# A change to a kernel

A Trainium2 kernel in Tile. Each change is traced through the code before it is run; then its result is given, and at the end why.

## The inputs

From the reference program:

~~~python
kernel_name = 'mk_conv_preact_d2_conv_nchw16_601811'
def setup_inputs(seed: int = 0):
    np.random.seed(seed)
    _w = jnp.asarray
    def _rec_inputs():
        import jax
        import jax.numpy as jnp
        _gk = jax.random.key(seed)
        x = -0.0003929 + 0.9999 * jax.random.normal(jax.random.fold_in(_gk, 1), (16, 16, 256, 256), jnp.float32)
        return x
    x = _rec_inputs()
    def _L0_conv_setup():
        import jax, jax.numpy as jnp
        import numpy as np
        K_SIZE = 3
        PAD = K_SIZE // 2
        def _diag_L(n, k):
            half = k // 2
            d = np.zeros(n, dtype=np.float32)
            d[:half] = 1.0
            d[n - half:] = 1.0
            if 2 * half < k:
                d[half] = 1.0
            return d
        def _circular_pad(w, H, W, k, p):
            w = jnp.roll(jnp.pad(jnp.flip(w, -1), ((0, 0), (0, 0), (0, 0), (0, W - k))), -p, axis=-1)
            w = jnp.roll(jnp.pad(jnp.flip(w, -2), ((0, 0), (0, 0), (0, H - k), (0, 0))), -p, axis=-2)
            return w
        key = jax.random.key(seed)
        kx, kw = jax.random.split(key)
        x = jax.random.normal(kx, (16, 16, 256, 256), dtype=jnp.float32)
        weight = jax.random.normal(kw, (16, 16, 3, 3), dtype=jnp.float32) * (2.0 / (16 * 9)) ** 0.5
        return {'x': x, 'weight': weight}
    _L0_conv_all = _L0_conv_setup()
    _L0_conv_in = {k: v for k, v in _L0_conv_all.items() if k in ('weight', )}
    del _L0_conv_all
    def _L1_conv_setup():
        import jax, jax.numpy as jnp
        import numpy as np
        TWO_PI = 2.0 * np.pi
        def _fftfreq(n, d):
            k = (jnp.arange(n) + n // 2) % n - n // 2
            return k.astype(jnp.float32) / (n * d)
        key = jax.random.key(seed)
        ks = jax.random.split(key, 7)
        B, Cin, Cout, Ny, Nx, M1, M2 = (16, 16, 16, 256, 256, 4, 4)
        scale = 1.0 / (Cin * Cout)
        def crand(k, shape):
            kr, ki = jax.random.split(k)
            return (scale * jax.random.uniform(kr, shape) + 1j * scale * jax.random.uniform(ki, shape)).astype(jnp.complex64)
        x = jax.random.normal(ks[0], (B, Cin, Ny, Nx), dtype=jnp.float32)
        ty = jnp.arange(Ny, dtype=jnp.float32).reshape(1, Ny)
        tx = jnp.arange(Nx, dtype=jnp.float32).reshape(1, Nx)
        weights_pole1 = crand(ks[1], (Cin, Cout, M1))
        weights_pole2 = crand(ks[2], (Cin, Cout, M2))
        weights_residue = crand(ks[3], (Cin, Cout, M1, M2))
        return {'x': x, 'ty': ty, 'tx': tx, 'weights_pole1': weights_pole1, 'weights_pole2': weights_pole2, 'weights_residue': weights_residue}
    _L1_conv_all = _L1_conv_setup()
    _L1_conv_in = {k: v for k, v in _L1_conv_all.items() if k in ('ty', 'tx', 'weights_pole1', 'weights_pole2', 'weights_residue', )}
    del _L1_conv_all
    return {
        "x": x,
        "L0_conv_weight": _L0_conv_in["weight"],
        "L1_conv_ty": _L1_conv_in["ty"],
        "L1_conv_tx": _L1_conv_in["tx"],
        "L1_conv_weights_pole1": _L1_conv_in["weights_pole1"],
        "L1_conv_weights_pole2": _L1_conv_in["weights_pole2"],
        "L1_conv_weights_residue": _L1_conv_in["weights_residue"],
    }
~~~

## The kernel

This version passes the check below. Parts that the changes do not touch are left out, as marked.

~~~python
from contextlib import ExitStack
import numpy as np
import concourse.bass as bass
import concourse.tile as tile
from concourse import mybir
from concourse._compat import with_exitstack
FP = mybir.dt.float32
AF = mybir.ActivationFunctionType
ALU = mybir.AluOpType
AX = mybir.AxisListType
PSUM = bass.MemoryType.PSUM
DRAM = bass.MemoryType.DRAM
B = 16
C = 16
N = 256
P = 128
PI = float(np.pi)
@with_exitstack
def conv_then_laplace_kernel(ctx: ExitStack, tc: tile.TileContext, a: dict, out: bass.AP):
    nc = tc.nc
    x = a["x"]
    cp = ctx.enter_context(tc.tile_pool(name="const", bufs=1))
    dp = ctx.enter_context(tc.tile_pool(name="scratch", bufs=1, space=DRAM))
    def load_consts():
        for t, src in later_loads:
            nc.sync.dma_start(out=t, in_=src)
    later_loads = []
    def const(name, shape, home=cp):
        t = home.tile(shape, FP, name=name, tag=name)
        later_loads.append((t, a[name]))
        return t
    cols = const("cols", [P, 24])
    proj = cp.tile([P, 2, B, 16, 2], FP, name="proj", tag="proj")
    def pitched(name, rows, row, *split):
        t = dp.tile([P, rows * (row + 256) + 1024], FP, name=name, tag=name)
        t = t[:, 0 : rows * (row + 256)].rearrange("p (r n) -> p r n", r=rows)[:, :, 0:row]
        return t.rearrange("p r (i j n) -> p r i j n", i=split[0], j=split[1]) if split else t
    vD = []
    for b in range(B // 4):
        t = dp.tile([P, C, 8 * N + 256], FP, name=f"vD{b}", tag=f"vD{b}")
        vD.append(t[:, :, 0 : 8 * N].rearrange("p c (b h x) -> p c b h x", b=4, h=2))
    aD = pitched("aD", 2 * C, N * B)
    yD = pitched("yD", 2 * C, N * B, 4, 4)
    cD = dp.tile([P, 4, 8, N], FP, name="cD", tag="cD")
    hD = dp.tile([7, 2, 16, C * C * 4], FP, name="hD", tag="hD")
    eD = [dp.tile([n, P, C, 2, P], FP, name=f"eD{n}", tag=f"eD{n}") for n in (2, 1)]
    def omega(o, k, d):
        nc.vector.tensor_scalar(o, k, d, 2.0 * PI, ALU.mult, ALU.mult)
    step = cp.tile([P, 2, 2], FP, name="step", tag="step")
    rd = cp.tile([P, 2], FP, name="rd", tag="rd")
    later_loads.append((step[:, 0], a["ty"][:, 0:2].to_broadcast([P, 2])))
    later_loads.append((step[:, 1], a["tx"][:, 0:2].to_broadcast([P, 2])))
    def inverse_steps():
        nc.vector.tensor_tensor(rd, step[:, :, 1], step[:, :, 0], ALU.subtract)
        nc.vector.tensor_scalar(rd, rd, float(N), None, ALU.mult)
        nc.vector.reciprocal(rd, rd)
    ptab = ExitStack()
    tp = ptab.enter_context(tc.tile_pool(name="tables", bufs=1))
    kmask = const("kmask", [P, C], tp)
    fold2 = const("fold2", [P, 2, 64], tp)
    vmr = tp.tile([P, 2, B, C], FP, name="vmr", tag="vmr")
    tabE = tp.tile([P, C + 1, P], FP, name="tabE", tag="tabE")
    tabO = tp.tile([P, C + 1, P], FP, name="tabO", tag="tabO")
    hB = tp.tile([P, 2, C, P], FP, name="hB", tag="hB")
    coef = [tp.tile([P, C, 4, 4, 2], FP, name=f"coef{j}", tag=f"coef{j}") for j in range(2)]
    later_loads.append((tabE[:, 0], a["trig"][:, 0]))
    later_loads.append((tabO[:, C], a["trig"][:, 1]))
    p1 = ExitStack()
    wp = p1.enter_context(tc.tile_pool(name="conv_w", bufs=1))
    xp = p1.enter_context(tc.tile_pool(name="xt", bufs=5))
    vp = p1.enter_context(tc.tile_pool(name="v_pair", bufs=3))
    fp = p1.enter_context(tc.tile_pool(name="v_far", bufs=2))
    jp = p1.enter_context(tc.tile_pool(name="junk", bufs=1))
    sp = p1.enter_context(tc.tile_pool(name="stats", bufs=2))
    sw = p1.enter_context(tc.tile_pool(name="setup", bufs=1))
    pc = p1.enter_context(tc.tile_pool(name="p_conv", bufs=6, space=PSUM))
    pst = p1.enter_context(tc.tile_pool(name="p_stat", bufs=1, space=PSUM))
    psu = p1.enter_context(tc.tile_pool(name="p_setup", bufs=1, space=PSUM))
    p1.enter_context(tc.manual_schedule())
    PARTS = range(0, 19, 2)
    def load_part(t, b, h, i, j):
        nc.sync.dma_start(
            out=t[:, i:j].rearrange("p (n r) x -> p n (r x)", r=2),
            in_=x[b][:, 8 * h + i // 2 : 8 * h + j // 2, 0 : 2 * (N + 2)],
        )
    def load_x(b, h):
        t = xp.tile([P, 18, N + 2], FP, name="xt", tag="xt")
        for i, j in zip(PARTS, PARTS[1:]):
            load_part(t, b, h, i, j)
        return t
    halves = {0: [load_x(0, 0), load_x(0, 1)]}
    def load1(name, shape, pool=wp):
        t = pool.tile(shape, FP, name=name, tag=name)
        nc.sync.dma_start(out=t, in_=a[name])
        return t
# ... lines 96 to 103 left out
    ones = tp.tile([P, P], FP, name="ones", tag="ones")
    nc.vector.memset(ones, 1.0)
    tiny = wp.tile([P, 8], FP, name="tiny", tag="tiny")
    nc.vector.memset(tiny, 1e-5)
    wsum = wp.tile([P, 2, 4, 32], FP, name="wsum", tag="xe")[:, 0]
    taps = wp.tile([P, 8], FP, name="taps", tag="taps")
    def sum_taps():
        nc.vector.tensor_reduce(wsum[:, 0], wband.rearrange("p h t m -> p m (h t)"), AX.X, ALU.add)
        nc.vector.tensor_scalar(wsum[:, 0], wsum[:, 0], 0.25, None, ALU.mult)
        for c in range(1, 4):
            nc.vector.tensor_copy(wsum[:, c], wsum[:, 0])
        ps = pst.tile([P, 512], FP, name="ps_stat", tag="ps_stat")
        nc.tensor.matmul(
            ps[:, 0:8], lhsT=wsum.rearrange("p c m -> p (c m)"), rhs=own, start=True, stop=True
        )
        nc.vector.tensor_scalar(taps, ps[:, 0:8], 16.0, None, ALU.mult)
    def newton(sd, var, tmp):
        st3 = nc.vector.scalar_tensor_tensor
        nc.vector.reciprocal(tmp, sd)
        st3(tmp, tmp, 0.5, var, ALU.mult, ALU.mult)
        st3(sd, sd, 0.5, tmp, ALU.mult, ALU.add)
    def x_stats(b):
        st = sp.tile([P, C, 6], FP, name="xst", tag="xst")
        def moments(j):
            r0 = 1 + 2 * (j % 8)
            nc.vector.bn_stats(st[:, j, :], halves[b][j // 8][:, r0 : r0 + 2, 1 : N + 1])
# ... lines 130 to 133 left out
        q = sp.tile([P, 80], FP, name="xq", tag="xq")
# ... lines 135 to 139 left out
        each = wp.tile([P, 2, P], FP, name="xe", tag="xe")
        st3 = nc.vector.scalar_tensor_tensor
        def gather():
            nc.vector.bn_aggr(both, st)
            for j in range(2):
                st3(each[:, j], pick, both[:, j : j + 1], pick, ALU.mult, ALU.mult)
        yield 16, gather
        ps = []
        def spread():
            ps.append(pst.tile([P, 512], FP, name="ps_stat", tag="ps_stat"))
            nc.tensor.matmul(
                ps[0][:, 0:N],
                lhsT=ones,
                rhs=each.rearrange("p s k -> p (s k)"),
                start=True,
                stop=True,
            )
        yield 13, spread
        def variances():
            z = ps[0][:, 0:N].rearrange("p (s g m) -> p s g m", s=2, g=8)
            d, dd = (each[:, j].rearrange("p (g m) -> p g m", g=8) for j in range(2))
            nc.vector.tensor_reduce(sm.rearrange("p (s g) -> p s g", s=2), z, AX.X, ALU.add)
            total = mu.unsqueeze(2).to_broadcast([P, 8, 16])
            st3(d, total, -1 / 16, z[:, 0], ALU.mult, ALU.add)
            st3(dd, d, 1.0, d, ALU.mult, ALU.mult)
            nc.vector.tensor_reduce(ss, dd, AX.X, ALU.add)
            st3(ss, ss, 1.0, sm[:, 8:16], ALU.mult, ALU.add)
            st3(var, ss, 1 / 16, tiny, ALU.mult, ALU.add)
        yield 11, variances
        yield 8, lambda: nc.scalar.activation(sd, var, AF.Sqrt)
        wc = sp.tile([P, 2, 3, 32], FP, name="wc", tag="wc")
# ... lines 171 to 188 left out
    sums = tp.tile([P, B, 12], FP, name="sums", tag="sums")
    shift = tp.tile([P, B], FP, name="shift", tag="shift")
    shift2 = tp.tile([P, B], FP, name="shift2", tag="shift2")
    def mirror(g, b, u, pair, hi):
        both, lo = pair[:, :, :, 0], pair[:, :, :, 1]
        nc.vector.scalar_tensor_tensor(
            both, lo, 1.0, hi, ALU.mult, ALU.add, accum_out=sums[:, b, u : u + 1]
        )
        nc.gpsimd.tensor_tensor(lo, lo, hi, ALU.subtract)
        folded.extend((g + 7 + k, b, u, pair, *divmod(k, 2)) for k in range(4))
        squared.append((g + 5, lambda: square(both, 4 + 2 * u, b, bias=shift2[:, b : b + 1])))
        squared.append((g + 7, lambda: square(lo, 5 + 2 * u, b)))
    def square(t, col, b, **by):
        junk = jp.tile([P, 4, N], FP, name="junk", tag="junk")
        nc.scalar.activation(
            junk,
            t.rearrange("p r j x -> p (r j) x"),
            AF.Square,
            accum_out=sums[:, b, col : col + 1],
            **by,
        )
    def conv(g):
        for c in range(4):
            for r in range(4):
# ... lines 213 to 217 left out
                if n == 0 and c == 0:
                    acc[r] = pc.tile([P, 2, N], FP, name="ps_conv", tag="ps_conv")
# ... lines 220 to 228 left out
        for r in (0, 1) if g % 6 == 5 else (2, 3) if g % 6 == 2 else ():
# ... lines 230 to 233 left out
            if r == 0:
                pair = vp.tile([P, 2, 2, 2, N], FP, name="pair", tag="pair")
                acc["v", 0] = pair, pair[:, :, :, 1]
            elif r == 2:
                far = fp.tile([P, 2, 2, N], FP, name="far", tag="far")
# ... lines 239 to 254 left out
    vs = tp.tile([P, 5, B], FP, name="vs", tag="vs")
    vrhs = tp.tile([P, 2, B, C], FP, name="vrhs", tag="vrhs")
    def v_stats(b0, b1, bank):
        bs, nb = slice(b0, b1), b1 - b0
        n = 16.0 * 512
        v2, d, mean, mu, e = (vs[:, j, bs] for j in range(5))
        tt, ts, st = (
            nc.vector.tensor_tensor,
            nc.vector.tensor_scalar,
            nc.vector.scalar_tensor_tensor,
        )
        nc.vector.tensor_reduce(mean, sums[:, bs, 0:4], AX.X, ALU.add)
        nc.vector.tensor_reduce(v2, sums[:, bs, 4:12], AX.X, ALU.add)
        ts(mean, mean, 1 / n, None, ALU.mult)
        tt(d, mean, shift[:, bs], ALU.add)
        tt(d, d, d, ALU.mult)
        st(v2, v2, 0.5 / n, d, ALU.mult, ALU.subtract)
        yield
        ps = bank()[:, 0:nb]
        nc.tensor.matmul(ps, lhsT=g128, rhs=mean, start=True, stop=True)
        yield
        nc.vector.tensor_copy(mu, ps)
        tt(d, mean, mu, ALU.subtract)
        tt(d, d, d, ALU.mult)
        tt(e, v2, d, ALU.add)
        r = vrhs[:, :, bs]
        shape = [P, nb, C]
        for j, z in enumerate((mean, e)):
            tt(
                r[:, j],
                m16.unsqueeze(1).to_broadcast(shape),
                z.unsqueeze(2).to_broadcast(shape),
                ALU.mult,
            )
        yield
        ps = bank()[:, 0 : 2 * nb * C]
        nc.tensor.matmul(
            ps, lhsT=ones, rhs=r.rearrange("p s b c -> p s (b c)"), start=True, stop=True
        )
        yield
        pm, pv = (
            ps[:, nb * C * j : nb * C * (j + 1)].rearrange("p (b c) -> p b c", b=nb)
            for j in range(2)
        )
        var, sd = r[:, 0], r[:, 1]
        ts(var, pv, 1e-5, None, ALU.add)
        nc.scalar.activation(sd, var, AF.Sqrt)
        ts(vmr[:, 1, bs], pm, -4.0, None, ALU.mult)
        yield
        newton(sd, var, vmr[:, 0, bs])
        nc.vector.reciprocal(vmr[:, 0, bs], sd)
    def make_poles():
        pz = sw.tile([P, 6 * 32, 16], FP, name="s_pz", tag="s_h")
# ... lines 308 to 312 left out
        top = sw.tile([P, 2], FP, name="s_top", tag="s_top")
# ... lines 314 to 335 left out
        rows = hD.rearrange("c s a n -> (c s) a n")
# ... lines 337 to 341 left out
    def make_hat(side):
        hatT = wp.tile([P, 6 * N], FP, name="hatT", tag="hatT")
        hatT = hatT[:, 0 : 2 * N].rearrange("p (j e t) -> p j e t", j=2, e=2)
        nc.sync.dma_start(out=hatT, in_=a[f"hatT{side}"])
        om = sw.tile([P, 3], FP, name="s_kcol", tag="s_kcol")
# ... lines 347 to 350 left out
        for half in range(2):
            five = sw.tile([P, 6, n], FP, name="s_h", tag="s_h")
            pr, npi, m, sq, nb = tiles = [five[:, j] for j in range(5)]
            g, b2 = (sw.tile([P, n], FP, name=t, tag=t) for t in ("s_den0", "s_den1"))
# ... lines 355 to 395 left out
            for eo in range(2):
                hv = to[eo].rearrange("p i (m r) -> p i m r", r=2)[:, 8 * half : 8 * half + 8]
                for ri, parts in enumerate(((pr, sq), (npi, nb))):
                    def mm(ps, eo=eo, parts=parts):
                        for j, src in enumerate(parts):
                            nc.tensor.matmul(
                                ps, lhsT=hatT[:, j, eo], rhs=src, start=j == 0, stop=j == 1
                            )
                    def evict(ps, o=hv[:, :, :, ri]):
                        nc.scalar.copy(o, ps.rearrange("p (i m) -> p i m", i=8))
                    jobs.append((mm, evict, left))
            while left[0]:
                yield
    def make_coef():
        rs = sw.tile([P, C, 4, 2], FP, name="s_rs", tag="s_rs")
# ... lines 411 to 413 left out
        u = sw.tile([P, 4, C, 4], FP, name="s_u", tag="s_u")
# ... lines 415 to 428 left out
    def make_c():
        space = wp.tile([P, 6 * N], FP, name="s_space", tag="hatT")
# ... lines 431 to 453 left out
        nm1 = sw.tile([P, 1], FP, name="s_nm1", tag="s_nm1")
# ... lines 455 to 463 left out
        parts = sw.tile([P, 6, 2 * N], FP, name="s_parts", tag="s_h")
        for k0 in range(0, C, 2):
# ... lines 466 to 468 left out
            den = sw.tile([P, 2, N], FP, name="s_cden", tag=f"s_den{at}")
# ... lines 470 to 509 left out
            for i0 in range(0, 4, 2):
                def mm(ps, i0=i0, num=num, w=w):
                    ps = ps.rearrange("p (i n) -> p i n", i=2)
                    for ii in range(2):
                        for odd in range(2):
                            halves_of = num[:, odd].rearrange("p (h n) -> p h n", h=2)
                            for st in range(2):
# ... lines 517 to 523 left out
                                )
                def evict(ps, i0=i0, c4=c4, k0=k0):
                    c = c4[:, i0 : i0 + 2]
                    ps = ps.rearrange("p (i n) -> p i n", i=2)
                    nc.scalar.copy(c, ps)
                    for odd in range(2):
                        rows = slice(64 * odd + 32, 64 * odd + 64)
                        nc.scalar.copy(c[rows, :, 0:N:P], ps[rows, :, P::-P])
                    if i0:
                        nc.sync.dma_start(out=cD[:, :, k0 // 2], in_=c4)
# ... lines 534 to 536 left out
    def chain(*gens):
        for gen in gens:
            yield from gen
# ... lines 540 to 552 left out
    def run_jobs(g, banks):
        for bank in banks:
            if jobs:
                mm, evict, left = jobs.pop(0)
                ps = bank.tile([P, 512], FP, name="ps_setup", tag=tags[bank])
                mm(ps)
                evicted.append((g + 1, lambda ps=ps, evict=evict: evict(ps), left))
        while evicted and evicted[0][0] <= g:
            _, evict, left = evicted.pop(0)
            evict()
            left[0] -= 1
    tags = {psu: "ps_setup", pst: "ps_stat"}
    slots = {11: (psu,), 3: (psu, pst), 19: (psu, pst)}
    early = v_stats(0, B - 4, lambda: pst.tile([P, 512], FP, name="ps_stat", tag="ps_stat"))
    for g in range(24 * B + 3):
        conv(g)
        past = g - 24 * (B - 4)
        if past in (12, 17, 20, 25, 28, 31):
            next(early, None)
        b, n = divmod(g, 24)
        if b + 2 < B and n % 12 > 2:
            h, k = n // 12, n % 12 - 3
            if k == 0:
                halves.setdefault(b + 2, []).append(
                    xp.tile([P, 18, N + 2], FP, name="xt", tag="xt")
                )
            load_part(halves[b + 2][h], b + 2, h, PARTS[k], PARTS[k + 1])
        for b, gen in at_step.get(g, ()):
            going.append([b, gen, next(gen)])
        for it in list(going):
            while it[2] is not None and g >= 24 * it[0] - it[2][0]:
                it[2][1]()
                it[2] = next(it[1], None)
            if it[2] is None:
                going.remove(it)
        run_jobs(g, (psu,) if n in slots and 12 <= past <= 31 else slots.get(n, ()))
        next(tables, None)
    for g in range(24 * B + 3, 48 * B):
        run_jobs(g, (psu, pst))
        if next(tables, "end") == "end" and not jobs and not evicted:
            break
    p1.close()
    p1 = ExitStack()
    def pool(stage, name, bufs=1, **kw):
        return stage.enter_context(tc.tile_pool(name=name, bufs=bufs, reuse_waits="tile", **kw))
# ... lines 598 to 607 left out
    u0 = pool(p1, "u0")
# ... lines 609 to 612 left out
    kp.tile([P, 1024], FP, name="between", tag="between")
    sgn = bp.tile([P, 2], FP, name="sgn", tag="sgn")
    m, n = cols[:, 16:17], cols[:, 17:18]
    def load_v(i, b0, eng=nc.sync):
        s = sp.tile([P, 4, 2, N], FP, name="s", tag="s")
        for j in range(0, 4, 2):
            eng.dma_start(out=s[:, j : j + 2], in_=vD[b0 // 4][:, i, j : j + 2])
        return s.rearrange("p b h x -> p h b x")
    def fold(i, b0, s):
        vf = f1.tile([P, 2, 2, 4, P], FP, name="vf", tag="vf")
# ... lines 623 to 628 left out
        vq = fp.tile([P, 2, 2, 4, 2, 64], FP, name="vq", tag="vq")
        def again(xo, eng):
            lo, hi = vf[:, xo, :, :, 0:64], vf[:, xo, :, :, P - 1 : 63 : -1]
            eng.tensor_tensor(vq[:, xo, :, :, 0], lo, hi, ALU.add)
            eng.tensor_tensor(vq[:, xo, :, :, 1], lo, hi, ALU.subtract)
        again(0, nc.vector)
        nc.vector.tensor_tensor(vf[:, 1], lo, hi, ALU.subtract)
        again(1, nc.gpsimd)
        return vq.rearrange("p e o b h x -> p e o b (h x)")
    def lines(i, b0, vf, t, j):
        for xo in range(2):
            ps = pa.tile([P, 512], FP, name="ps_y", tag="ps_y")
            nc.tensor.matmul(
                ps[:, 0:N],
                lhsT=vf[:, xo, 0, j],
                rhs=tabE[:, 0 : i + 2 : i + 1],
                start=True,
                stop=False,
                skip_group_check=True,
            )
            nc.tensor.matmul(
                ps[:, P : P + N],
                lhsT=vf[:, xo, 1, j],
                rhs=tabO[:, i : C + 1 : C - i],
                start=False,
                stop=True,
                skip_group_check=True,
            )
            nc.scalar.activation(
                t[:, xo, j].rearrange("p l n -> p (l n)"),
                ps[:, 0:384],
                AF.Copy,
                scale=vmr[:, 0, b0 + j, i : i + 1],
            )
    def columns(i, b0, t, spec, psd):
# ... lines 664 to 674 left out
        for j in range(0, 4, 2):
            ps = [px.tile([P, 2, 2, P], FP, name="ps_x", tag="ps_x") for _ in range(2)]
# ... lines 677 to 691 left out
        for j, even, odd in pairs:
            q = kpp.tile([P, 2, P, 2], FP, name="q", tag="q")
            nc.scalar.copy(q, odd)
            qs.append(q)
        for (j, even, odd), q in zip(pairs, qs):
# ... lines 697 to 701 left out
        return pairs, qs
    def first_slots(b0, spec, pairs, qs):
        flat = spec.rearrange("p r f b -> p (r f) b")
        for (j, even, odd), q in zip(pairs, qs):
            bs = slice(b0 + j, b0 + j + 2)
            nc.vector.tensor_copy(flat[:, 0:385:384, bs], even[:, :, 0])
            nc.gpsimd.tensor_tensor(
                flat[:, 256:127:-128, bs],
                q[:, :, 0],
                sgn.unsqueeze(2).to_broadcast([P, 2, 2]),
                ALU.mult,
            )
    def project(i, psd):
        for part in range(2):
            cf = coef[part][:, i].rearrange("p k q s -> p (k q s)")
            cf = cf.unsqueeze(1).to_broadcast([P, B, 32])
            ac = proj[:, part].rearrange("p b m s -> p b (m s)")
            if i == 0:
                nc.vector.tensor_tensor(ac, psd, cf, ALU.mult)
            else:
                pr = prp.tile([P, B, 32], FP, name="pr", tag="pr")
                nc.vector.tensor_tensor(pr, psd, cf, ALU.mult)
                nc.gpsimd.tensor_tensor(ac, ac, pr, ALU.add)
    units = [(i, b0) for i in range(C) for b0 in range(0, B, 4)]
    p2 = ExitStack()
    kp = pool(p2, "m_const", side="right")
    up = {"v": pool(p2, "v", side="right"), "u0": u0}
    p2k = kp.tile([P, 32, 2], FP, name="p2k", tag="p2k")
    nc.sync.dma_start(out=p2k, in_=a["pole2_k"])
    omg = kp.tile([P, 33, 4], FP, name="kgrp", tag="kgrp")
    nc.sync.dma_start(out=omg, in_=a["kgrp"])
    mcol = kp.tile([P, 11], FP, name="mcol", tag="mcol")
# ... lines 734 to 738 left out
    prU = kp.tile([P, 4, 32], FP, name="prU", tag="prU")
    pims = kp.tile([P, 32], FP, name="pims", tag="pims")
    def first_constants():
        omega(omg, omg, rd[:, 1:2])
        nc.vector.tensor_scalar(pims, p2k[:, :, 1], sset, None, ALU.mult)
        nc.vector.tensor_tensor(prU[:, 0], p2k[:, :, 0], p2k[:, :, 0], ALU.mult)
        nc.vector.tensor_scalar(prU[:, 1], p2k[:, :, 0], m0, -1.0, ALU.mult, ALU.mult)
        nc.vector.tensor_scalar(prU[:, 2], p2k[:, :, 0], m1, -1.0, ALU.mult, ALU.mult)
    def weights(g):
        shape = [P, 32, 4]
        u = up["u" if g else "u0"].tile([P, 3, 32, 4], FP, name="u", tag="u")
        w, den, e = (u[:, j] for j in range(3))
        pr2, pre, pim = (prU[:, j].unsqueeze(2).to_broadcast(shape) for j in range(3))
        nc.vector.tensor_tensor(
            w,
            omg[:, g].unsqueeze(1).to_broadcast(shape),
            pims.unsqueeze(2).to_broadcast(shape),
            ALU.subtract,
        )
        nc.vector.tensor_tensor(den, w, w, ALU.mult)
        nc.vector.tensor_tensor(den, den, pr2, ALU.add)
        yield
        nc.vector.reciprocal(den, den)
        nc.vector.scalar_tensor_tensor(e, w, m1, pre, ALU.mult, ALU.add)
        nc.vector.scalar_tensor_tensor(w, w, nm0, pim, ALU.mult, ALU.add)
        yield
        v = up["v"].tile([P, 32, 2, 4], FP, name="v", tag="v")
        nc.vector.tensor_tensor(v[:, :, 0], e, den, ALU.mult)
        nc.vector.tensor_tensor(v[:, :, 1], w, den, ALU.mult)
        if g == 0:
            yield
        wt = wp.tile([P, 4, 8, 32], FP, name="w", tag="w")
        v2 = v.rearrange("p a r s -> p a (r s)")
        w4 = wt.rearrange("p a k (i m) -> p (a k) i m", i=4)
        if g == 0:
            for i in range(4):
                nc.scalar.activation(w4[:, :, i], v2, AF.Copy, scale=m4[:, i : i + 1])
            return wt
        full = [P, 32, 4, 8]
        nc.gpsimd.tensor_tensor(
            w4,
            v2.unsqueeze(2).to_broadcast(full),
            m4.unsqueeze(1).unsqueeze(3).to_broadcast(full),
            ALU.mult,
        )
        return wt
    loaded = {u: load_v(*units[u], nc.sync if u else nc.gpsimd) for u in range(3)}
    vq = fold(*units[0], loaded.pop(0))
    nc.vector.memset(sgn[:, 0:1], -1.0)
    nc.vector.memset(sgn[:, 1:2], 1.0)
    rest = v_stats(B - 4, B, lambda: pa.tile([P, 512], FP, name="ps_y", tag="ps_y"))
    last, first_weights = None, weights(0)
    for u in range(len(units) + 1):
        at = units[u] if u < len(units) else None
        if at is not None:
            now = vq
            t = lp.tile([P, 2, 4, 3, P], FP, name="t", tag="t")
            if u + 1 < len(units):
                vq = fold(*units[u + 1], loaded.pop(u + 1))
                if u + 3 < len(units):
                    loaded[u + 3] = load_v(*units[u + 3])
                if u < 2:
                    next(rest)
            for j in range(2):
                lines(*at, now, t, j)
        if last is not None:
            i, b0 = last[:2]
            if b0 == 0:
                spec = (a0, a1)[i % 2].tile([P, 2, N, B], FP, name="spec", tag="spec")
                psd = pd.tile([P, B, 32], FP, name="psd", tag="psd")
            done = columns(*last, spec, psd)
        if at is not None:
            for j in range(2, 4):
                lines(*at, now, t, j)
                if u < 2:
                    next(rest, None)
        if u == len(units) - 4:
            first_constants()
        if len(units) - 4 < u < len(units):
            next(first_weights)
        if last is not None:
            first_slots(b0, spec, *done)
            if b0 == B - 4:
                project(i, psd)
                (nc.sync if i + 1 < C else nc.scalar).dma_start(
                    out=aD[:, 2 * i : 2 * i + 2], in_=spec.rearrange("p r f b -> p r (f b)")
                )
        last = (*at, t) if at is not None else None
    p1.close()
    ptab.close()
    yp = pool(p2, "yt", 3)
    g0 = pool(p2, "sg0")
    a0 = pool(p2, "abd0")
    wp = pool(p2, "w", 2)
    ep = pool(p2, "exps")
    up["u"] = pool(p2, "u")
    a1 = pool(p2, "abd2")
    tp = pool(p2, "ct")
    a2 = pool(p2, "abd3")
    g1 = pool(p2, "sg1")
    pg = pool(p2, "p_s", 4, space=PSUM)
    pm = pool(p2, "p_mix", 4, space=PSUM)
    def new_sg(g):
        return (g0, g1)[g % 2].tile([P, N, 2 * C], FP, name="sg", tag="sg")
    pair = a0.tile([P, 4, 4, 2, 16, B], FP, name="abd01", tag="abd01")
    abd = [pair[:, :, :, j] for j in range(2)] + [
        z.tile([P, 4, 4, 16, B], FP, name=f"abd{j}", tag=f"abd{j}") for j, z in ((2, a1), (3, a2))
    ]
    ct = tp.tile([P, 4, 8, N], FP, name="ct", tag="ct")
    nc.sync.dma_start(out=ct, in_=cD)
    def next_step(steps, w):
        try:
            next(steps)
        except StopIteration as e:
            return e.value
        return w
    def at_once(steps):
        while True:
            try:
                next(steps)
            except StopIteration as e:
                return e.value
    def sums(n, w):
        ps = [pg.tile([P, 2, N], FP, name="ps_s", tag="ps_s") for _ in range(2)]
        for q in range(2):
            for iq in range(4):
                for odd in range(2):
                    rows = slice(64 * odd, 64 * odd + 64)
                    nc.tensor.matmul(
                        ps[odd][32 * iq : 32 * iq + 32, q],
                        lhsT=w[rows, iq, 2 * n + q],
                        rhs=ct[rows, iq, 2 * n + q],
                        start=True,
                        stop=True,
                    )
        return ps
    swap = [p ^ 4 for p in range(32)]
    def spread(n, *pairs, odds=(0, 1)):
        for odd in odds:
            for to, src in pairs:
                k = 4 * n + 2 * odd
                nc.scalar.activation(to[..., k : k + 2], src[odd], AF.Copy, scale=nsgn)
            for to, src in pairs:
                k = 4 * n + 2 * (1 - odd)
                nc.vector.stream_shuffle(to[..., C + k : C + k + 2], src[1 - odd], swap)
    def first_sums():
        nc.gpsimd.memset(pair, 0.0)
        wt, w128 = at_once(first_weights), at_once(weights(32))
        load(0, 1)
        steps, w1 = weights(1), None
        nc.vector.tensor_tensor(accs, proj[:, :, :, :, 0], proj[:, :, :, :, 1], ALU.add)
        sg = new_sg(0)
        other = up["u"].tile([P, 2, 2 * C], FP, name="other", tag="other")
        for h, w in enumerate((wt, w128)):
            for n in range(4):
                fy = slice(P * h, P * h + P)
                ps = sums(n, w)
                spread(
                    n,
                    (sg[:, fy], [z[:, :, fy].rearrange("p q n -> p n q") for z in ps]),
                    (other[:, 1 - h], [z[:, :, P * (1 - h)] for z in ps]),
                )
                if 4 * h + n in (3, 4, 5):
                    w1 = next_step(steps, w1)
        for h in range(2):
            o, d = sg[:, P * h], other[:, h]
            nc.vector.tensor_tensor(d, d, o, ALU.subtract)
            nc.vector.scalar_tensor_tensor(o, d, fixrow, o, ALU.mult, ALU.add)
        for jq in range(2, 4):
            nc.gpsimd.memset(abd[jq], 0.0)
            load(0, jq)
        return sg, w1
    jmat = ep.tile([P, 3, P], FP, name="jmat", tag="s_ex")
    nc.sync.dma_start(out=jmat, in_=a["jmat"])
    def finish_projections():
        o2 = cp.tile([P, B, 2, 16], FP, name="o2", tag="proj")
        for ro in range(2):
            ps = pm.tile([P, B, 16], FP, name="ps_o", tag="ps_mix")
            nc.tensor.matmul(ps, lhsT=jmat[:, 0], rhs=accs[:, ro], start=True, stop=False)
            nc.tensor.matmul(ps, lhsT=jmat[:, 2 - ro], rhs=accs[:, 1 - ro], start=False, stop=True)
            nc.vector.tensor_copy(o2[:, :, ro], ps)
        return o2
    def load(g, jq, rows=range(4)):
        if jq == 0:
            return
        for s in rows:
            src = aD[4 * g + s].rearrange("r (c h n) -> r c h n", c=4, h=4)
            if jq == 1:
                nc.sync.dma_start(
                    out=pair[s::4, s].rearrange("r c h j b -> r c (h j b)"),
                    in_=src[:, :, 0:2].rearrange("r c h n -> r c (h n)"),
                )
            else:
                nc.sync.dma_start(
                    out=abd[jq][s::4, s].rearrange("r c j b -> r c (j b)"), in_=src[:, :, jq]
                )
    def mix(n, sg, yt):
        ps = pm.tile([P, 4, 2, 4, B], FP, name="ps_mix", tag="ps_mix")
        jq = n // 4
        for j in range(4):
            cc, jj = divmod(4 * (n % 4) + j, 8)
            for t in range(2):
                f = 128 * t + 64 * cc + 16 * jq + 2 * jj
                nc.tensor.matmul(
                    ps[64 * t : 64 * t + 64, j],
                    lhsT=sg[:, f : f + 2].rearrange("p f m -> p (f m)"),
                    rhs=abd[jq][:, :, 2 * t + cc, 2 * jj : 2 * jj + 2].rearrange(
                        "p s j b -> p j s b"
                    ),
                    start=True,
                    stop=True,
                )
        j0 = 4 * (n % 4)
        return yt[:, :, :, j0 : j0 + 4], ps.rearrange("p j o s b -> p o (s b) j")
    def store(g, jq, yt):
        for c in range(4):
            nc.sync.dma_start(
                out=yD[4 * g : 4 * g + 4, :, c, jq].rearrange("s k n -> k s n"),
                in_=yt[32 * c : 32 * c + 32, c % 2].rearrange("p (s b) j -> p s (b j)", s=4),
            )
# ... lines 959 to 961 left out
        at = yD[0]
# ... lines 963 to 974 left out
    def make_exps(which):
        pl = ep.tile([P, C, 2], FP, name="s_pl", tag="s_pl")
        nc.sync.dma_start(out=pl, in_=a[f"pole_e{which + 1}"])
        t = ep.tile([P, N], FP, name="s_t", tag="s_t")
        nc.sync.dma_start(out=t, in_=a[("ty", "tx")[which]].to_broadcast([P, N]))
        most, least = (cols[:, j : j + 1] for j in ((8, 10), (11, 18))[which])
        sign, phase, turns = (cols[:, 2 + 3 * which + j : 3 + 3 * which + j] for j in range(3))
        pim = ep.tile([P, C], FP, name="s_pim", tag="s_pim")
        for _ in range(4):
            yield
        nc.gpsimd.tensor_scalar(pim, pl[:, :, 1], sign, None, ALU.mult)
        for q in range(8):
            th = ep.tile([P, 2, N], FP, name="s_th", tag="s_th")
            rn = ep.tile([P, N], FP, name="s_rn", tag="s_rn")
            tmp = ep.tile([P, N], FP, name="s_tmp", tag="s_tmp")
            ex = ep.tile([P, 2, N], FP, name="s_ex", tag="s_ex")
            for j in range(2):
                i = 2 * q + j
                nc.gpsimd.tensor_scalar(th[:, j], t, pim[:, i : i + 1], None, ALU.mult)
            magic = 1.5 * 2.0**23
            c1 = 6.28125
            c2 = float(np.float32(1.93500518798828125e-3))
            c3 = 2 * np.pi - c1 - c2
            for j in range(2):
                z = th[:, j]
                nc.gpsimd.tensor_scalar(rn, z, 1.0 / (2 * PI), turns, ALU.mult, ALU.add)
                nc.gpsimd.tensor_scalar(rn, rn, magic, magic, ALU.add, ALU.subtract)
                for c in (c1, c2, c3):
                    nc.gpsimd.tensor_scalar(tmp, rn, float(c), None, ALU.mult)
                    nc.gpsimd.tensor_tensor(z, z, tmp, ALU.subtract)
                yield
            nc.gpsimd.tensor_scalar(th, th, most, least, ALU.min, ALU.max)
            for j in range(2):
                i = 2 * q + j
                nc.scalar.activation(ex[:, j], t, AF.Exp, scale=pl[:, i, 0:1])
            yield True
            yield
            nc.scalar.activation(th, th, AF.Sin, bias=phase)
            yield True
            nc.gpsimd.tensor_tensor(th, th, ex, ALU.mult)
            for op, eo in ((ALU.add, 0), (ALU.subtract, 1)):
                nc.gpsimd.tensor_tensor(
                    ex[:, :, eo * P : eo * P + P], th[:, :, 0:P], th[:, :, N - 1 : P - 1 : -1], op
                )
            yield
            for o in range(2 - which):
                nc.sync.dma_start(
                    out=eD[which][o, :, 2 * q : 2 * q + 2].rearrange("p i e t -> p i (e t)"),
                    in_=ex,
                )
            yield
    p2.enter_context(tc.manual_schedule())
    accs = yp.tile([P, 2, B, 16], FP, name="accs", tag="yt")
    ahead, wt = first_sums()
# ... lines 1029 to 1031 left out
    for g in range(32):
        sg, w_now = ahead, wt
        if g == 0:
            steps = weights(2)
            next(steps)
        ahead = new_sg(g + 1) if g < 31 else None
        for n in range(4):
            if ahead is not None and n % 2 == 0:
                banks = [sums(n + j, w_now) for j in range(2)]
            evict = banks[n % 2] if ahead is not None else []
            yt = yp.tile([P, 2, 4 * B, 16], FP, name="yt", tag="yt")
            for m in range(4):
                if evict and m < 2:
                    spread(n, (ahead, [z.rearrange("p q n -> p n q") for z in evict]), odds=(m,))
                o, src = mix(4 * n + m, sg, yt)
                (nc.vector.tensor_copy if m >= (2 if late else 3) else nc.scalar.copy)(o, src)
            if n == 1 and g < 31:
                load(g + 1, n)
            store(g, n, yt)
            if n != 1 and g < 31:
                load(g + 1, n)
            if n == 1 and unmix is not None:
                next(unmix, None)
            if n == 3:
                steps = weights(g + 3) if g < 29 else iter(())
            wt = next_step(steps, None) or wt
            late = g and next(exps, None)
        if g == 30:
            unmix = unmix_first()
            next(unmix)
    for _ in exps:
        pass
# ... lines 1064 to 1072 left out
    hp = pool(p3, "pl", 3)
    up = pool(p3, "ud", 2)
    eyp = pool(p3, "ey", 2)
    hsp = pool(p3, "hl", 2)
# ... lines 1077 to 1079 left out
    et = ep.tile([P, C, 2, P], FP, name="et", tag="et")
    turned = eD[0].rearrange("o p k e t -> (o p) k e t")
    inv = kp.tile([P, 5, P], FP, name="inv", tag="inv")
    nc.gpsimd.dma_start(out=inv, in_=a["inv"])
    cx, sx, nsx, cosY, sinY = (inv[:, j] for j in range(5))
    kap = cols[:, 19:20]
    p3.enter_context(tc.manual_schedule())
    def new_yk(k):
        return [(y0, y1)[k % 2].tile([P, 2, 8, B, 16], FP, name="yk", tag="yk") for _ in range(2)]
    def load_images(yk, b0, rows, eng):
        at = slice(16 * b0, 16 * b0 + 64)
        for r in range(2):
            eng.dma_start(
                out=yk[r][rows].rearrange("p h c b j -> p (h c) (b j)")[:, :, at],
                in_=yD[rows, C * r].rearrange("p c h n -> p (c h) n")[:, :, at],
            )
    def load_tables(k, eng=nc.gpsimd):
        eng.dma_start(out=et[:, k], in_=eD[1][0, :, k])
        ey = eyp.tile([P, 4, 2, P], FP, name="ey", tag="ey")
        for j in range(4):
            eng.dma_start(out=ey[:, j], in_=turned[P - 32 * j : 2 * P - 32 * j, k])
        return ey
    def at(k):
        return k // 4 * 4 + k % 2 * 2 + k // 2 % 2
    def load_quarter(k, n, yk):
        r, h = divmod(n, 2)
        nc.sync.dma_start(
            out=yk[r][:, h].rearrange("p c b j -> p (c b j)"),
            in_=yD[:, C * r + at(k), 2 * h : 2 * h + 2].rearrange("p c h n -> p (c h n)"),
        )
    def load_v(k, b0):
        vl = vp.tile([P, 4, 2, N], FP, name="vl", tag="vl")
        for j in range(0, 4, 2):
            nc.sync.dma_start(out=vl[:, j : j + 2], in_=vD[b0 // 4][:, k, j : j + 2])
        return vl
    def combine(b0, yk, step=4):
        u = up.tile([P, 4, 4, P], FP, name="u", tag="ud")
        for j in range(0, 4, step):
            combine_images(yk, slice(b0 + j, b0 + j + step), u[:, j : j + step])
        return u
# ... lines 1120 to 1135 left out
    def transient_x(k, b0):
        ps_h = [pf.tile([P, 2, N], FP, name="ps_h", tag="ps_f") for _ in range(4)]
# ... lines 1138 to 1148 left out
        hs = hsp.tile([P, 8, N], FP, name="hs", tag="hs")
# ... lines 1150 to 1152 left out
    def along_x(u):
        ps = pp.tile([P, 4, P], FP, name="ps_p", tag="ps_p")
        for n, (at, tab) in enumerate(((0, cx), (3, sx), (1, nsx), (2, cx))):
            nc.tensor.matmul(ps[:, at], lhsT=u[:, n], rhs=tab, start=True, stop=True)
        pt = hp.tile([P, 2, N], FP, name="pt", tag="pt")
        nc.scalar.copy(pt, ps.rearrange("p (e n) x -> p e (n x)", e=2))
        return pt
    def transient(ey, hs):
        ps = pf.tile([P, 2, N], FP, name="ps_f", tag="ps_f")
        for e in range(2):
            nc.tensor.matmul(
                ps[:, e], lhsT=ey[:, e], rhs=hs, start=e == 0, stop=False, skip_group_check=True
            )
        return ps
    def along_y(ey, hs, pt, r, ps=None):
# ... lines 1168 to 1172 left out
        else:
            ps = pf.tile([P, 2, N], FP, name="ps_f", tag="ps_f")
# ... lines 1175 to 1177 left out
        q = qp.tile([P, 2, P], FP, name="q", tag="q")
# ... lines 1179 to 1181 left out
    def put_out(k, b0, r, vl):
        nc.vector.scalar_tensor_tensor(r, vl, 0.5, r, ALU.mult, ALU.add)
        ol = op.tile([P, 4, 2, N], FP, name="ol", tag="ol")
        nc.vector.tensor_tensor(ol[:, :, 0], r[:, :, 0], r[:, :, 1], ALU.add)
        nc.vector.tensor_tensor(ol[:, :, 1], r[:, :, 0], r[:, :, 1], ALU.subtract)
        for j in range(0, 4, 2):
            nc.sync.dma_start(out=out[k, b0 // 4, :, j : j + 2], in_=ol[:, j : j + 2])
    units = [(k, b0) for k in range(C) for b0 in range(0, B, 4)]
# ... lines 1190 to 1197 left out
    def load_ahead(n):
        nonlocal y_next
        k, quarter = n // 4 + 1, n % 4
        if k < C:
            if quarter == 0:
                y_next = new_yk(k)
            load_quarter(k, quarter, y_next)
    y_next = None
    load_ahead(0)
    last = None
    for n, (k, b0) in enumerate(units):
# ... lines 1209 to 1223 left out
        r = rp.tile([P, 4, 2, N], FP, name="r", tag="r")
# ... lines 1225 to 1312 left out
    same = p[:, None] // 2 == p[None] // 2
# ... lines 1314 to 1322 left out
    rows = 64 * np.arange(2)[:, None, None] + 2 * np.arange(33) - 1 + np.arange(2)[:, None]
    rows = np.concatenate([np.pad(rows, ((0, 0), (0, 0), (1, 0))), np.pad(N - 1 - rows, ((0, 0), (0, 0), (0, 1)))])
# ... lines 1325 to 1336 left out
    def pairs(z):
        z = np.ascontiguousarray(z)
        return z.view(np.float32).reshape(z.shape + (2,))
    p1, p2, rs = (
        pairs(np.asarray(z))
        for z in (L1_conv_weights_pole1, L1_conv_weights_pole2, L1_conv_weights_residue)
    )
# ... lines 1344 to 1354 left out
def kernel(**inputs):
# ... lines 1356 to 1359 left out
    for name, v in {**_laid_out(**inputs), **_constants()}.items():
        arrays[f"in_{name}"] = v
        args[name] = nc.dram_tensor(f"in_{name}", v.shape, mybir.dt.from_np(v.dtype), kind="ExternalInput").ap()
    out = nc.dram_tensor("out_y", (C, B // 4, P, 4, 2, N), FP, kind="ExternalOutput").ap()
# ... lines 1364 to 1369 left out
~~~

## The check

Each version is built for the chip and then run in the instruction-level simulator with its race detector on. The run must end, and the outputs must be finite and agree with the reference within bounds. A version can fail by a data race, a semaphore race, a deadlock, NaN or inf, wrong values, a read of memory that it has not written, or a refusal by the build. The simulator fills memory that was never written with NaN and refuses most reads of bytes that still belong to an earlier tile. Tile gives a tile its slot at its first write; tiles of one tag take their slots in the order in which the code first writes them, while other ready work may be reordered; a deadlock over slots is found when the kernel is built.

## Change 1, to the kernel above

~~~diff
--- before.py
+++ after.py
@@ -605,7 +605,7 @@
     kpp = pool(p1, "sines", 3)
     prp = pool(p1, "prod", 2)
     bp = pool(p1, "b_const")
-    u0 = pool(p1, "u0")
+    u0 = pool(p1, "u0", 2)
     pa = pool(p1, "p_y", 3, space=PSUM)
     px = pool(p1, "p_x", 4, space=PSUM)
     pd = pool(p1, "p_d", space=PSUM)
@@ -746,7 +746,7 @@
         nc.vector.tensor_scalar(prU[:, 2], p2k[:, :, 0], m1, -1.0, ALU.mult, ALU.mult)
     def weights(g):
         shape = [P, 32, 4]
-        u = up["u" if g else "u0"].tile([P, 3, 32, 4], FP, name="u", tag="u")
+        u = up["u" if g % 32 else "u0"].tile([P, 3, 32, 4], FP, name="u", tag="u")
         w, den, e = (u[:, j] for j in range(3))
         pr2, pre, pim = (prU[:, j].unsqueeze(2).to_broadcast(shape) for j in range(3))
         nc.vector.tensor_tensor(
@@ -762,6 +762,8 @@
         nc.vector.scalar_tensor_tensor(e, w, m1, pre, ALU.mult, ALU.add)
         nc.vector.scalar_tensor_tensor(w, w, nm0, pim, ALU.mult, ALU.add)
         yield
+        if g == 32:
+            yield
         v = up["v"].tile([P, 32, 2, 4], FP, name="v", tag="v")
         nc.vector.tensor_tensor(v[:, :, 0], e, den, ALU.mult)
         nc.vector.tensor_tensor(v[:, :, 1], w, den, ALU.mult)
@@ -770,7 +772,7 @@
         wt = wp.tile([P, 4, 8, 32], FP, name="w", tag="w")
         v2 = v.rearrange("p a r s -> p a (r s)")
         w4 = wt.rearrange("p a k (i m) -> p (a k) i m", i=4)
-        if g == 0:
+        if g % 32 == 0:
             for i in range(4):
                 nc.scalar.activation(w4[:, :, i], v2, AF.Copy, scale=m4[:, i : i + 1])
             return wt
@@ -787,7 +789,7 @@
     nc.vector.memset(sgn[:, 0:1], -1.0)
     nc.vector.memset(sgn[:, 1:2], 1.0)
     rest = v_stats(B - 4, B, lambda: pa.tile([P, 512], FP, name="ps_y", tag="ps_y"))
-    last, first_weights = None, weights(0)
+    last, first_weights = None, [weights(0), weights(32)]
     for u in range(len(units) + 1):
         at = units[u] if u < len(units) else None
         if at is not None:
@@ -812,16 +814,18 @@
                 lines(*at, now, t, j)
                 if u < 2:
                     next(rest, None)
-        if u == len(units) - 4:
+        if u == len(units) - 7:
             first_constants()
-        if len(units) - 4 < u < len(units):
-            next(first_weights)
+        if len(units) - 7 < u < len(units):
+            next(first_weights[(u - len(units)) // 3 + 2])
         if last is not None:
             first_slots(b0, spec, *done)
             if b0 == B - 4:
                 project(i, psd)
+                rows = slice(0, P if i + 1 < C else 16)
                 (nc.sync if i + 1 < C else nc.scalar).dma_start(
-                    out=aD[:, 2 * i : 2 * i + 2], in_=spec.rearrange("p r f b -> p r (f b)")
+                    out=aD[rows, 2 * i : 2 * i + 2],
+                    in_=spec[rows].rearrange("p r f b -> p r (f b)"),
                 )
         last = (*at, t) if at is not None else None
     p1.close()
@@ -839,7 +843,7 @@
     pg = pool(p2, "p_s", 4, space=PSUM)
     pm = pool(p2, "p_mix", 4, space=PSUM)
     def new_sg(g):
-        return (g0, g1)[g % 2].tile([P, N, 2 * C], FP, name="sg", tag="sg")
+        return (g0, g1)[g % 2].tile([P, N + 1 - g % 2, 2 * C], FP, name="sg", tag="sg")[:, 0 : N + (g == 0)]
     pair = a0.tile([P, 4, 4, 2, 16, B], FP, name="abd01", tag="abd01")
     abd = [pair[:, :, :, j] for j in range(2)] + [
         z.tile([P, 4, 4, 16, B], FP, name=f"abd{j}", tag=f"abd{j}") for j, z in ((2, a1), (3, a2))
@@ -858,16 +862,17 @@
                 next(steps)
             except StopIteration as e:
                 return e.value
-    def sums(n, w):
+    def sums(n, w, turned=False):
         ps = [pg.tile([P, 2, N], FP, name="ps_s", tag="ps_s") for _ in range(2)]
         for q in range(2):
             for iq in range(4):
                 for odd in range(2):
                     rows = slice(64 * odd, 64 * odd + 64)
+                    c = ct[rows, iq, 2 * n + q].rearrange("p (h n) -> p h n", h=2)
                     nc.tensor.matmul(
-                        ps[odd][32 * iq : 32 * iq + 32, q],
+                        ps[odd][32 * iq : 32 * iq + 32, q].rearrange("p (h n) -> p h n", h=2),
                         lhsT=w[rows, iq, 2 * n + q],
-                        rhs=ct[rows, iq, 2 * n + q],
+                        rhs=c[:, ::-1] if turned else c,
                         start=True,
                         stop=True,
                     )
@@ -883,31 +888,29 @@
                 nc.vector.stream_shuffle(to[..., C + k : C + k + 2], src[1 - odd], swap)
     def first_sums():
         nc.gpsimd.memset(pair, 0.0)
-        wt, w128 = at_once(first_weights), at_once(weights(32))
+        wt, w128 = (at_once(steps) for steps in first_weights)
         load(0, 1)
-        steps, w1 = weights(1), None
-        nc.vector.tensor_tensor(accs, proj[:, :, :, :, 0], proj[:, :, :, :, 1], ALU.add)
+        nc.gpsimd.memset(abd[2], 0.0)
+        load(0, 2)
+        nc.sync.dma_start(
+            out=aD[16:P, 2 * C - 2 : 2 * C], in_=spec[16:P].rearrange("p r f b -> p r (f b)")
+        )
+        nc.gpsimd.tensor_tensor(accs, proj[:, :, :, :, 0], proj[:, :, :, :, 1], ALU.add)
         sg = new_sg(0)
         other = up["u"].tile([P, 2, 2 * C], FP, name="other", tag="other")
         for h, w in enumerate((wt, w128)):
             for n in range(4):
-                fy = slice(P * h, P * h + P)
-                ps = sums(n, w)
+                ps = sums(n, w, h == 1)
+                fy = slice(P * h, P * h + P + 1)
                 spread(
-                    n,
-                    (sg[:, fy], [z[:, :, fy].rearrange("p q n -> p n q") for z in ps]),
-                    (other[:, 1 - h], [z[:, :, P * (1 - h)] for z in ps]),
+                    n, (sg[:, fy], [z[:, :, 0 : P + 1].rearrange("p q n -> p n q") for z in ps])
                 )
-                if 4 * h + n in (3, 4, 5):
-                    w1 = next_step(steps, w1)
+            nc.scalar.copy(other[:, 1 - h], sg[:, P * (1 + h)])
         for h in range(2):
             o, d = sg[:, P * h], other[:, h]
             nc.vector.tensor_tensor(d, d, o, ALU.subtract)
             nc.vector.scalar_tensor_tensor(o, d, fixrow, o, ALU.mult, ALU.add)
-        for jq in range(2, 4):
-            nc.gpsimd.memset(abd[jq], 0.0)
-            load(0, jq)
-        return sg, w1
+        return sg
     jmat = ep.tile([P, 3, P], FP, name="jmat", tag="s_ex")
     nc.sync.dma_start(out=jmat, in_=a["jmat"])
     def finish_projections():
@@ -1025,7 +1028,7 @@
             yield
     p2.enter_context(tc.manual_schedule())
     accs = yp.tile([P, 2, B, 16], FP, name="accs", tag="yt")
-    ahead, wt = first_sums()
+    ahead, wt = first_sums(), None
     o2 = finish_projections()
     unmix = None
     exps, late = chain(make_exps(0), make_exps(1)), None
@@ -1036,18 +1039,29 @@
             next(steps)
         ahead = new_sg(g + 1) if g < 31 else None
         for n in range(4):
-            if ahead is not None and n % 2 == 0:
-                banks = [sums(n + j, w_now) for j in range(2)]
-            evict = banks[n % 2] if ahead is not None else []
+            if g == 0 and n == 0:
+                w_now = at_once(weights(1))
+                nc.gpsimd.memset(abd[3], 0.0)
+            if g == 0:
+                sets = ((), (0,), (1,), (2, 3))[n]
+            else:
+                sets = (n,) if ahead is not None else ()
+            if g == 0:
+                banks = {j: sums(j, w_now) for j in sets}
+            elif sets and n % 2 == 0:
+                banks = {j: sums(j, w_now) for j in (n, n + 1)}
+            evict = [banks[j] for j in sets]
             yt = yp.tile([P, 2, 4 * B, 16], FP, name="yt", tag="yt")
             for m in range(4):
-                if evict and m < 2:
-                    spread(n, (ahead, [z.rearrange("p q n -> p n q") for z in evict]), odds=(m,))
+                for j, ps in zip(sets, evict) if m < 2 else ():
+                    spread(j, (ahead, [z.rearrange("p q n -> p n q") for z in ps]), odds=(m,))
                 o, src = mix(4 * n + m, sg, yt)
                 (nc.vector.tensor_copy if m >= (2 if late else 3) else nc.scalar.copy)(o, src)
             if n == 1 and g < 31:
                 load(g + 1, n)
             store(g, n, yt)
+            if g == 0 and n == 0:
+                load(0, 3)
             if n != 1 and g < 31:
                 load(g + 1, n)
             if n == 1 and unmix is not None:
~~~

### Trace

1. The diff, hunk by hunk.
- `u0 = pool(p1, "u0", 2)`: two slots of 3·32·4·4 = 1536 B.
- `weights`: g = 0 and g = 32 take `u` from `u0`; g = 32 gets one more `yield`; both make `w` with four ScalarE copies.
- `first_weights` becomes a list; the stepping window is u = 58..63, indexed `(u - len(units)) // 3 + 2`.
- The last `aD` store keeps rows 0..15; rows 16..127 move to `first_sums`.
- `new_sg`: even g gets 257 rows, sliced to 257 only at g = 0.
- `sums(..., turned)`: the two halves of `ct` may be swapped.
- `first_sums`: `weights(1)` is gone; `abd[2]` is set and loaded earlier; `abd[3]` leaves; `accs` moves to GpSimd; `other` is copied from `sg`; only `sg` is returned.
- Main loop: `wt` starts as None; at g = 0, n = 0 it runs `at_once(weights(1))` and the `abd[3]` memset; at g = 0 the `sets` are (), (0,), (1,), (2, 3); `load(0, 3)` follows the first store.

2. Stepping of `first_weights`. u = 58, 59, 60 give -6//3+2 = 0, -5//3+2 = 0, -4//3+2 = 0; u = 61, 62, 63 give 1. `weights(0)` gets three steps and stops after writing `v`. `weights(32)` gets yield 1, yield 2 and the added yield, so its `v` is written later, inside `at_once`. `first_constants()` runs at u = 57, before u = 58, so `omg`, `pims` and `prU` are written in time.

3. Does the single `v` slot trap the two? `v(0)` is read by the four activations traced first in `first_sums`; `v(32)` is written after them. `w` has two slots, for g = 0 and g = 32. No cycle here on the `v` or `w` tags.

4. Late reads: `weights(32)` reads `e`, `den` and `w` in `u0` after `p1.close()`, and the new store reads `spec[16:P]` after it too. Do later tiles take those bytes first? `u0` is the last printed SBUF pool of that stage. The new stage, stacked in order from 4256 B of `const`, is yt 24576 → 28832, sg0 32896 → 61728, abd0 32768 → 94496, w 8192 → 102688, exps 7360 → 110048, u 1536 + 256 → 111840, abd2 16384 → 128224, ct 32768 → 160992, abd3 16384 → 177376, sg1 → 210144. The moved `abd[3]` memset and `sg(1)` are both first written after these reads in the code. Whether `spec` clears `ct` depends on pool lines 598 to 604, which are left out. This point stays open and carries no verdict.

5. Space in that stage: 210144 plus the printed right side (p2k 256, kgrp 544, mcol 64, prU 512, pims 128, v 1024 = 2528) is 212672 B. The Trainium skill's SBUF page gives about 208 KiB usable, 212992 B. It fits with the 128 B growth of `sg0`, lines 734 to 738 aside.

6. Swapped halves. For h = 1, `c[:, ::-1]` puts `ct` columns 128..255 in PSUM columns 0..127 and `ct` column 0 in column 128. `sg[:, 128:257]` takes columns 0..128, so `sg[:, 256]` is the w128 sum at frequency 0. For h = 0, `sg[:, 128]` is the wt sum at 128, copied to `other[:, 1]` before h = 1 overwrites it. Then `other[:, 0]` comes from `sg[:, 256]`. These equal the removed `z[:, :, P * (1 - h)]` values; each matmul still writes 256 fp32 columns in one bank.

7. GpSimd operands: `accs` and `proj` are SBUF, so the moved addition is legal. `abd[2]` and `abd[3]` are SBUF as well.

8. The rows split in DRAM: `load(0, jq)` reads `aD[0..3]`, and rows 16 and up are first needed at g = 4, after the store traced in `first_sums`. The needed rows 0..15 were stored earlier.

9. PSUM in the loop: g = 0, n = 3 uses two calls of `sums`, four `ps_s` tiles, with four slots; the tiles for sets 0 and 1 have been evicted by n = 1 and n = 2. At g = 1, n = 1 the dict from n = 0 still holds key 1. At g = 31 `sets` is empty. The indices hold.

10. The new place of `weights(1)`. Pool: `up["u"] = pool(p2, "u")`, where `bufs=1`; tag "u" has one slot. (`other` has its own tag.) At g = 0 the unchanged lines `steps = weights(2)` and `next(steps)` run before the n loop. That step takes u(2) and writes `w` and `den` into it, then stops at the first `yield`. `reciprocal`, both `scalar_tensor_tensor` lines and the two `v` products of g = 2 still have to read it.

11. Then n = 0 runs `w_now = at_once(weights(1))`. Its first write, `nc.vector.tensor_tensor(w, ...)`, needs a slot of tag "u". The one slot belongs to u(2). Is u(2) finished anywhere between? The next touch of `steps` is `wt = next_step(steps, None) or wt`, at the end of the n = 0 body, after `at_once` has traced all of `weights(1)`. So u(1) waits for the release of u(2), and the release waits for VectorE work that stands later on the same engine in the manual schedule.

12. Could reordering free it? The last readers of u(2) write v(2). Pool "v" has one slot, and the code writes v(1) before v(2); first writes of a tag keep code order. v(1) needs u(1), u(1) needs u(2) released, u(2) needs its readers that write v(2), and v(2) needs v(1) written and released. The cycle closes even if other work moves.

13. Does the removed code explain the difference? Before the change `weights(1)` was driven three times in `first_sums` at 4h + n = 3, 4, 5: first yield, second yield, return. It had finished with u and v before `weights(2)` began. The move put it between step one and step two of `weights(2)`, which undoes that order.

14. Weighing: the values, bank use and rows of steps 6 to 9 come out right; the late reads of step 4 rest on unseen layout. The cycle of steps 10 to 12 depends only on printed lines and holds on every schedule. Slot cycles are found when the kernel is built, ahead of any simulated access. The expected result is a deadlock over the single "u" slot, between `weights(2)` half done and `weights(1)`.

Verdict before the run: it deadlocks (chance of passing: 4 in 100).

### Result

The version deadlocked.

~~~text
DeadlockException: Deadlock detected!
Tile u_15074 (needed by I-15075, InstTensorTensor from kernel.py::752) is waiting for a slot of tag 'u' (without tag= or offset=, a tile's tag is its name) of pool 'u' (bufs=1); all of that tag's slots are held by u_15069.
If the tiles on a line above must be live at the same time, raise bufs= for their tag or give some of them another tag.
  line 1378, in kernel: with tile.TileContext(nc) as tc:
~~~

## Trying a fix

Steps 10 to 12 found it: u_15069 is the half-done tile of `weights(2)`, u_15074 that of `weights(1)`, and I-15075 at line 752 is its first write. Finishing `weights(1)` before `next(steps)` restores the order; a second slot would cost 1536 B.

~~~diff
--- before.py
+++ after.py
@@ -1035,11 +1035,10 @@
     for g in range(32):
         sg, w_now = ahead, wt
-        if g == 0:
-            steps = weights(2)
-            next(steps)
         ahead = new_sg(g + 1) if g < 31 else None
         for n in range(4):
             if g == 0 and n == 0:
                 w_now = at_once(weights(1))
+                steps = weights(2)
+                next(steps)
                 nc.gpsimd.memset(abd[3], 0.0)
             if g == 0:
~~~

`weights(1)` now ends its reads of `u` before `weights(2)` writes that slot, and `v` and `w` follow the same order. `weights(2)` still gets its first step before the n = 0 `next_step` and returns at n = 1, so `wt` is ready for g = 1. No space is added. The risk left is a second fault that the deadlock hid, chiefly in the late reads of `spec` and `u0` over left-out pool lines. Chance of passing: 85 in 100.

The patched version passed the check.

The run confirms the order: with `weights(1)` finished before `next(steps)`, the build goes through and the values agree; the patched version was not run on a chip. The patch cures the fault and keeps every hunk of the change; it orders only what the single "u" slot requires. The late reads of `spec` and `u0` raised no error, though no run tested those hunks alone.

## Why change 1 failed

The deciding rule is that first writes of one tag keep code order, and a slot is freed only after the last access to the tile that holds it. It comes from Tile's slot behaviour and the code.

On a chip. The build stops while the instructions are being ordered, so no program exists and nothing reaches a chip.

The trace in hindsight. Steps 10 to 12 decided it, and step 13 found what had kept the order before: the three removed drives at 4h + n = 3, 4, 5. Recounted, the 64 units give the window u = 58 to 63, and the printed sizes sum to 210144 + 2528 = 212672 B. Step 4 rested on left-out pool lines and was left open. The patched version keeps those late reads, the 257-row `sg` and the turned `sums`, so its pass shows that they, and the space, raise no fault in the build or the simulator.

To carry over. When a generator that takes a tile from a tag is moved, check whether suspended generators, each between its tile's first write and last access, hold all slots of that tag at the new place. The build deadlocks if the accesses that would free a slot are ordered behind the tile that waits for it.
